# A change to a kernel

A Trainium2 kernel in Tile for eight cores. Each change is traced through the code before it is run; then its result is given, and at the end why.

## The inputs

From the reference program:

~~~python
kernel_name = 'mk_decoder_postln_d1_seqx_r4_ecc4c3'
~~~

The reference program's inputs, by name, type and shape, before any split over the cores:

~~~text
x: bfloat16 [32, 256, 256]
ctx_1024: bfloat16 [32, 120, 256]
fside_1xSxS2_0: bfloat16 [1, 256, 120]
L0_attn_Wq: bfloat16 [256, 256]
L0_attn_Wk: bfloat16 [16, 256]
L0_attn_Wv: bfloat16 [16, 256]
L0_xattn_W1: bfloat16 [256, 256]
L0_xattn_b1: bfloat16 [256]
L0_xattn_W2: bfloat16 [256, 256]
L0_xattn_b2: bfloat16 [256]
L0_ffn_Wg: bfloat16 [8, 256]
L0_ffn_W1: bfloat16 [8, 1024, 256]
L0_ffn_b1: bfloat16 [8, 1024]
L0_ffn_Wo: bfloat16 [256, 512]
L0_ffn_bo: bfloat16 [256]
~~~

## The kernel

This version passes the check below. Lines that stand in the diff are not repeated here, as marked.

~~~python
import concourse.bass as bass
import concourse.tile as tile
from concourse import mybir
BF = mybir.dt.bfloat16
F32 = mybir.dt.float32
ALU = mybir.AluOpType
# ... lines 7 to 15 stand in the diff
        "x": (MESH, None, None),
        "ctx_1024": (MESH, None, None),
        "L0_ffn_W1": (MESH, None, None),
        "L0_ffn_b1": (MESH, None),
    }
def kernel(tc, ins, outs):
    nc = tc.nc
    x, ctxd, fside = ins["x"], ins["ctx_1024"], ins["fside_1xSxS2_0"]
    out = outs[0]
    from contextlib import ExitStack
    with ExitStack() as es:
        cp = es.enter_context(tc.sbuf_pool(name="cp", bufs=1))
# ... lines 28 to 34 stand in the diff
            nc.sync.dma_start(out=x_n[b][:], in_=x[b].rearrange("(t p) d -> p t d", p=128))
        wq_n = cp.tile([128, 2, 256], BF, name="wq_n")
        nc.scalar.dma_start(out=wq_n[:], in_=ins["L0_attn_Wq"].rearrange("(t p) d -> p t d", p=128))
        wkv_n = cp.tile([32, 256], BF, name="wkv_n")
        nc.scalar.dma_start(out=wkv_n[0:16, :], in_=ins["L0_attn_Wk"][:, :])
        nc.scalar.dma_start(out=wkv_n[16:32, :], in_=ins["L0_attn_Wv"][:, :])
        w1x = cp.tile([128, 2, 256], BF, name="w1x")
        nc.sync.dma_start(out=w1x[:], in_=ins["L0_xattn_W1"].rearrange("(t p) d -> p t d", p=128))
        w2x = cp.tile([128, 2, 256], BF, name="w2x")
        nc.sync.dma_start(out=w2x[:], in_=ins["L0_xattn_W2"].rearrange("(t p) d -> p t d", p=128))
        ctx_n = cp.tile([120, 4, 256], BF, name="ctx_n")
        nc.sync.dma_start(out=ctx_n[:], in_=ctxd.rearrange("b j d -> j b d"))
        fs = cp.tile([128, 2, 120], BF, name="fs")
        nc.sync.dma_start(out=fs[:], in_=fside[0].rearrange("(t p) j -> p t j", p=128))
        w1f = cp.tile([128, 8, 256], BF, name="w1f")
        nc.sync.dma_start(out=w1f[:], in_=ins["L0_ffn_W1"][0].rearrange("(k p) d -> p k d", p=128))
        wo_n = cp.tile([128, 2, 512], BF, name="wo_n")
        nc.sync.dma_start(out=wo_n[:], in_=ins["L0_ffn_Wo"].rearrange("(t p) d -> p t d", p=128))
        wg_n = cp.tile([8, 256], BF, name="wg_n")
        nc.sync.dma_start(out=wg_n[:], in_=ins["L0_ffn_Wg"][:, :])
        b1x = cp.tile([128, 2], BF, name="b1x")
        b2x = cp.tile([128, 2], BF, name="b2x")
        with nc.allow_non_contiguous_dma(reason="bias columns"):
            nc.sync.dma_start(out=b1x[:], in_=ins["L0_xattn_b1"].rearrange("(t p) -> p t", p=128))
            nc.sync.dma_start(out=b2x[:], in_=ins["L0_xattn_b2"].rearrange("(t p) -> p t", p=128))
        bo_b = cp.tile([128, 256], BF, name="bo_b")
        nc.sync.dma_start(out=bo_b[:], in_=ins["L0_ffn_bo"][:].partition_broadcast(128))
        idf = cp.tile([128, 128], F32, name="idf")
        nc.gpsimd.memset(idf[:], 0.0)
        nc.gpsimd.affine_select(out=idf[:], in_=idf[:], pattern=[[-1, 128]], compare_op=ALU.not_equal,
                                fill=1.0, base=0, channel_multiplier=1)
        ident = cp.tile([128, 128], BF, name="ident")
        nc.vector.tensor_copy(ident[:], idf[:])
        negh = cp.tile([128, 8], F32, name="negh")
        nc.gpsimd.memset(negh[:], -0.5)
        upper = cp.tile([128, 128], BF, name="upper")
        nc.gpsimd.memset(upper[:], 1.0)
        nc.gpsimd.affine_select(out=upper[:], in_=upper[:], pattern=[[1, 128]], compare_op=ALU.is_gt,
                                fill=0.0, base=0, channel_multiplier=-1)
        ones = cp.tile([128, 128], BF, name="ones")
        nc.gpsimd.memset(ones[:], 1.0)
        one8 = cp.tile([128, 8], F32, name="one8")
        nc.gpsimd.memset(one8[:], 1.0)
# ... lines 78 to 92 stand in the diff
        p = pm.tile([128, 2, 256], BF, name="p_t", tag="m")
        for kt in range(2):
            for mt in range(2):
                T(p[:, kt, mt * 128:(mt + 1) * 128], wq_n[:, mt, kt * 128:(kt + 1) * 128])
        nc.scalar.copy(wqT[:], p[:])
        wvT = cp.tile([128, 2, 16], BF, name="wvT")
        wkz = cp.tile([128, 2, 2, 4, 32], BF, name="wkz")
        nc.vector.memset(wkz[:], 0.0)
        p = pm.tile([128, 2, 32], BF, name="p_t", tag="m")
        for kt in range(2):
            T(p[:, kt, :], wkv_n[:, kt * 128:(kt + 1) * 128])
        nc.vector.tensor_copy(wvT[:], p[:, :, 16:32])
        for e in range(2):
            for kt in range(2):
                nc.vector.tensor_copy(wkz[:, kt, e, :, 16 * e:16 * e + 16],
                                      p[:, kt, 0:16].unsqueeze(1).to_broadcast([128, 4, 16]))
        xT = [cp.tile([128, 2, 256], BF, name=f"xT{b}") for b in range(4)]
        qT = [cp.tile([128, 2, 256], BF, name=f"qT{b}") for b in range(4)]
        kT = [cp.tile([128, 2, 256], BF, name=f"kT{b}") for b in range(4)]
        va = [cp.tile([128, 2, 17], BF, name=f"va{b}") for b in range(4)]
        def qkv(b):
            p = pm.tile([128, 2, 256], BF, name="p_t", tag="m")
            for kt in range(2):
# ... lines 116 to 127 stand in the diff
                    nc.tensor.matmul(p[:, e, :], wkz[:, kt, e].rearrange("p a b -> p (a b)"), xT[b][:, kt, :],
# ... lines 129 to 156 stand in the diff
                for kt in range(2):
                    s = pbig.tile([128, 4, 256], F32, name="s", tag="big")
                    for e in range(2):
                        for gi in range(2):
                            r = 32 * (g0 + gi)
                            nc.tensor.matmul(s[:, 2 * gi + e, :],
                                             kT[b][r:r + 32, e, kt * 128:(kt + 1) * 128],
                                             qT[b][r:r + 32, mt, :], start=True, stop=True)
# ... lines 165 to 182 stand in the diff
        def xprep():
            w2T = cp.tile([128, 2, 256], BF, name="w2T")
            p = pm.tile([128, 2, 256], BF, name="p_t", tag="m")
            for kt in range(2):
# ... lines 187 to 192 stand in the diff
                for m in range(2):
# ... lines 194 to 199 stand in the diff
                for m in range(2):
# ... lines 201 to 206 stand in the diff
                for m in range(2):
                    nc.tensor.matmul(p[:, ot:ot + 1], w2T[:, m, ot * 128:(ot + 1) * 128], b1x[:, m:m + 1],
                                     start=m == 0, stop=m == 1)
# ... lines 210 to 221 stand in the diff
                for kt in range(2):
# ... lines 223 to 234 stand in the diff
                                 start=ot == 0, stop=ot == 1)
            for t in range(2):
                nc.vector.scalar_tensor_tensor(mb[:, :, t, :], p[:], 1.0 / 16,
                                               fs[:, t, :].unsqueeze(1).to_broadcast([128, 4, 120]),
                                               ALU.mult, ALU.add)
        wall = cp.tile([128, 8, 2048], BF, name="wall")
        wgT = cp.tile([128, 2, 8], BF, name="wgT")
# ... lines 242 to 268 stand in the diff
                    T(p[:, k, t * 128:(t + 1) * 128], wo_n[:, t, k * 128:(k + 1) * 128])
            nc.vector.tensor_copy(woT[:], p[:])
        def transpose_tokens(dst, src):
            p = pm.tile([128, 2, 256], BF, name="p_t", tag="m")
            for kt in range(2):
# ... lines 274 to 282 stand in the diff
            p = pm.tile([128, 2, 120], F32, name="p_t", tag="m")
            for t in range(2):
# ... lines 285 to 290 stand in the diff
            nc.vector.tensor_reduce(nm[:], s2[:], axis=AX.X, op=ALU.max, negate=True)
            P2 = wp.tile([128, 2, 120], BF, name="P2")
            sm = sp.tile([128, 2], F32, name="sm")
# ... lines 294 to 299 stand in the diff
            for t in range(2):
# ... lines 301 to 329 stand in the diff
            for t in range(2):
# ... lines 331 to 336 stand in the diff
            nc.vector.tensor_tensor(oh[:], iota8[:].unsqueeze(1).to_broadcast([128, 2 * TG, 8]),
                                    fi[:].rearrange("p k t -> p (k t)").unsqueeze(2).to_broadcast([128, 2 * TG, 8]),
                                    ALU.is_equal)
            ohs = wp.tile([128, TG, 8], BF, name="ohs")
            nc.vector.tensor_tensor(ohs[:], oh[:, 0:TG, :], oh[:, TG:2 * TG, :], ALU.add)
            p = pm.tile([128, TG + 1, 8], F32, name="p_t", tag="m")
            nc.tensor.matmul(p[:, 0:TG, :].rearrange("p a b -> p (a b)"), upper[:],
                             ohs[:].rearrange("p a b -> p (a b)"),
                             start=True, stop=False, skip_group_check=True)
            for t in range(TG):
# ... lines 347 to 355 stand in the diff
            nc.vector.tensor_tensor(base[:], inc[:], cnt[:], ALU.subtract)
            slot = sp.tile([128, TG, 8], F32, name="slot")
            nc.vector.tensor_tensor(slot[:], p[:, 0:TG, :], base[:].unsqueeze(1).to_broadcast([128, TG, 8]), ALU.add)
            pr = sp.tile([128, 2, TG, 8], F32, name="pr")
            nc.vector.tensor_tensor(pr[:], oh[:].rearrange("p (k t) e -> p k t e", k=2),
                                    slot[:].unsqueeze(1).to_broadcast([128, 2, TG, 8]), ALU.mult)
# ... lines 362 to 374 stand in the diff
            nc.scalar.activation(eg[:], d[:], ACTF.Exp)
            zs = sp.tile([128, TG], F32, name="zs")
            nc.vector.tensor_reduce(zs[:], eg[:], axis=AX.X, op=ALU.add)
            us = sp.tile([128, TG], F32, name="us")
            nc.vector.tensor_tensor(us[:], eg[:, :, 0], eg[:, :, 1], ALU.add)
            dn = sp.tile([128, TG], F32, name="dn")
            nc.vector.scalar_tensor_tensor(dn[:], zs[:], 1e-9, us[:], ALU.mult, ALU.add)
            rd = sp.tile([128, TG], F32, name="rd")
            nc.vector.reciprocal(rd[:], dn[:])
            nc.vector.scalar_tensor_tensor(wts[g][:], eg[:, :, 0:2], 0.5, rd[:].unsqueeze(2).to_broadcast([128, TG, 2]),
# ... lines 385 to 411 stand in the diff
                                      reason="all scatters land first")
        wflat = wall[:].rearrange("p e f -> p (e f)")
        def expert(g, v):
            p = pm.tile([128, 2, 128], BF, name="p_t", tag="m")
# ... lines 416 to 461 stand in the diff
                inc = cc.remote_dma_broadcast_einops(every[b][:], res[b][:].rearrange("p a b -> p (a b)"),
                                                     remote_sem=recv, repeat="R p f -> S p R f")
                cc.wait_inc(recv, inc, acquire=[every[b][:]])
            for t in range(2):
# ... lines 466 to 500 stand in the diff
~~~

## The check

Each version is built for the chip and then run in the instruction-level simulator with its race detector on. The run must end, and the outputs must be finite and agree with the reference within bounds. A version can fail by a data race, a semaphore race, a deadlock, NaN or inf, wrong values, a read of memory that it has not written, or a refusal by the build. The simulator fills memory that was never written with NaN and refuses most reads of bytes that still belong to an earlier tile. Tile gives a tile its slot at its first write; tiles of one tag take their slots in the order in which the code first writes them, while other ready work may be reordered; a deadlock over slots is found when the kernel is built.

## Change 1, to the kernel above

~~~diff
--- before.py
+++ after.py
@@ -7,9 +7,10 @@
 ACTF = mybir.ActivationFunctionType
 AX = mybir.AxisListType
 ALL = [list(range(8))]
-TG = 4
-NH = 4 * TG + 8
-NV = NH // 2
+GROUPS = [[0, 1], [2, 3]]
+TGS = [2 * len(bs) for bs in GROUPS]
+NVS = [2 * t + 7 for t in TGS]
+GOF = {b: (g, 2 * i) for g, bs in enumerate(GROUPS) for i, b in enumerate(bs)}
 MESH = ("core_a", "core_b", "hbm")
 def input_shard_spec():
     return {
@@ -28,7 +29,7 @@
         wp = es.enter_context(tc.sbuf_pool(name="wp", bufs=2))
         sp = es.enter_context(tc.sbuf_pool(name="sp", bufs=4))
         pbig = es.enter_context(tc.psum_pool(name="pbig", bufs=2))
-        po = es.enter_context(tc.psum_pool(name="po", bufs=2))
+        po = es.enter_context(tc.psum_pool(name="po", bufs=1))
         pm = es.enter_context(tc.psum_pool(name="pm", bufs=2))
         x_n = [cp.tile([128, 2, 256], BF, name=f"x_n{b}") for b in range(4)]
         for b in range(4):
@@ -78,15 +79,14 @@
         iota8 = cp.tile([128, 8], F32, name="iota8")
         nc.gpsimd.iota(iota8[:], pattern=[[1, 8]], base=0, channel_multiplier=0,
                        allow_small_or_imprecise_dtypes=True)
-        iota64 = cp.tile([1, NH], F32, name="iota64")
-        nc.gpsimd.iota(iota64[:], pattern=[[64, NH]], base=0, channel_multiplier=0,
+        iotat = cp.tile([1, max(NVS)], F32, name="iotat")
+        nc.gpsimd.iota(iotat[:], pattern=[[128, max(NVS)]], base=0, channel_multiplier=0,
                        allow_small_or_imprecise_dtypes=True)
-        xg = [cp.tile([128, NV, 256], BF, name=f"xg{g}") for g in range(2)]
+        xg = [cp.tile([128, NVS[g], 256], BF, name=f"xg{g}") for g in range(2)]
         nc.gpsimd.memset(xg[1][:], 0.0)
-        Xs = [nc.dram_tensor(f"Xs{g}", [NV * 128, 256], BF).ap() for g in range(2)]
-        Ys = [nc.dram_tensor(f"Ys{g}", [NV * 128, 256], BF).ap() for g in range(2)]
-        for g in range(2):
-            nc.sync.dma_start(out=Xs[g].rearrange("(p v) d -> p (v d)", p=128), in_=xg[1][:].rearrange("p v d -> p (v d)"))
+        Xs = [nc.dram_tensor(f"Xs{g}", [NVS[g] * 128, 256], BF).ap() for g in range(2)]
+        Ys = [nc.dram_tensor(f"Ys{g}", [NVS[g] * 128, 512], BF).ap() for g in range(2)]
+        xg = [cp.tile([128, NVS[g], 256], BF, name=f"xg{g}") for g in range(2)]
         def T(dst, src):
             nc.tensor.transpose(dst, src, ident[0:src.shape[0], 0:src.shape[0]])
         wqT = cp.tile([128, 2, 256], BF, name="wqT")
@@ -116,12 +116,14 @@
                 for t in range(2):
                     T(p[:, kt, t * 128:(t + 1) * 128], x_n[b][:, t, kt * 128:(kt + 1) * 128])
             nc.vector.tensor_copy(xT[b][:], p[:])
+            yield
             p = pm.tile([128, 2, 256], F32, name="p_t", tag="m")
             for mt in range(2):
                 for kt in range(2):
                     nc.tensor.matmul(p[:, mt, :], wqT[:, kt, mt * 128:(mt + 1) * 128], xT[b][:, kt, :],
                                      start=kt == 0, stop=kt == 1)
             nc.scalar.copy(qT[b][:], p[:])
+            yield
             p = pm.tile([128, 2, 256], F32, name="p_t", tag="m")
             for e in range(2):
                 for kt in range(2):
@@ -129,28 +131,41 @@
                                      start=kt == 0, stop=kt == 1)
             nc.vector.tensor_copy(kT[b][:], p[:])
             nc.vector.memset(va[b][:, :, 16:17], 1.0)
+            yield
             p = pm.tile([128, 2, 16], F32, name="p_t", tag="m")
             for t in range(2):
                 for kt in range(2):
                     nc.tensor.matmul(p[:, t, :], xT[b][:, kt, t * 128:(t + 1) * 128], wvT[:, kt, :],
                                      start=kt == 0, stop=kt == 1)
             nc.vector.tensor_copy(va[b][:, :, 0:16], p[:])
-        def ln(z, outp):
+        def ln(z, outp, last=None):
             st = sp.tile([128, 2, 6], F32, name="st")
             mv = sp.tile([128, 2, 2], F32, name="mv")
             for t in range(2):
                 nc.vector.bn_stats(st[:, t, :], z[:, t, :])
                 nc.vector.bn_aggr(mv[:, t, :], st[:, t, :])
+            rs = sp.tile([128, 2], F32, name="rs")
             ve = sp.tile([128, 2], F32, name="ve")
-            nc.gpsimd.tensor_scalar(ve[:], mv[:, :, 1], 1e-5, None, ALU.add)
-            rs = sp.tile([128, 2], F32, name="rs")
+            nc.vector.tensor_scalar(ve[:], mv[:, :, 1], 1e-5, None, ALU.add)
             nc.gpsimd.tensor_tensor(rs[:], ve[:], negh[:, 0:2], ALU.pow)
-            for t in range(2):
-                nc.vector.tensor_scalar(outp[:, t, :], z[:, t, :], mv[:, t, 0:1], rs[:, t:t + 1],
+            n = 256 if last is None else 255
+            for t in range(2):
+                nc.vector.tensor_scalar(outp[:, t, 0:n], z[:, t, 0:n], mv[:, t, 0:1], rs[:, t:t + 1],
                                         ALU.subtract, ALU.mult)
+            if last is not None:
+                for t in range(2):
+                    nc.gpsimd.tensor_scalar(last[:, t:t + 1], z[:, t, 255:256], mv[:, t, 0:1], rs[:, t:t + 1],
+                                            ALU.subtract, ALU.mult)
         x1 = [cp.tile([128, 2, 256], BF, name=f"x1_{b}") for b in range(4)]
         def attention(b):
-            o = [po.tile([128, 16, 17], F32, name="o", tag="o") for t in range(2)]
+            o = [po.tile([128, 16, 17], F32, name=f"o{t}", tag=f"o{t}") for t in range(2)]
+            def pv(hg, Ps):
+                for hh in range(4):
+                    for t in range(2):
+                        for kt in range(2):
+                            nc.tensor.matmul(o[t][:, hg * 4 + hh, :], Ps[kt][:, hh, t * 128:(t + 1) * 128],
+                                             va[b][:, kt, :], start=kt == 0, stop=kt == 1)
+            prev = None
             for hg in range(4):
                 mt, g0 = hg // 2, 2 * (hg % 2)
                 Ps = []
@@ -165,18 +180,21 @@
                     P = wp.tile([128, 4, 256], BF, name="P", bufs=4)
                     nc.scalar.activation(P[:], s[:], ACTF.Exp, scale=0.25)
                     Ps.append(P)
-                for hh in range(4):
-                    for t in range(2):
-                        for kt in range(2):
-                            nc.tensor.matmul(o[t][:, hg * 4 + hh, :], Ps[kt][:, hh, t * 128:(t + 1) * 128],
-                                             va[b][:, kt, :], start=kt == 0, stop=kt == 1)
+                    yield
+                if prev is not None:
+                    pv(hg - 1, prev)
+                prev = Ps
+            yield
+            pv(3, prev)
+            yield
             z = wp.tile([128, 2, 256], F32, name="z1")
             for t in range(2):
                 r = sp.tile([128, 16], F32, name="r16")
                 nc.vector.reciprocal(r[:], o[t][:, :, 16])
                 nc.vector.tensor_tensor(z[:, t, :].rearrange("p (h d) -> p h d", d=16), o[t][:, :, 0:16],
                                         r[:].unsqueeze(2).to_broadcast([128, 16, 16]), ALU.mult)
-            nc.gpsimd.tensor_tensor(z[:], z[:], x_n[b][:], ALU.add)
+                nc.gpsimd.tensor_tensor(z[:, t, :], z[:, t, :], x_n[b][:, t, :], ALU.add)
+            yield
             ln(z, x1[b])
         G = cp.tile([128, 2, 480], BF, name="G")
         mb = cp.tile([128, 4, 2, 120], F32, name="mb")
@@ -187,6 +205,7 @@
                 for mt in range(2):
                     T(p[:, kt, mt * 128:(mt + 1) * 128], w2x[:, mt, kt * 128:(kt + 1) * 128])
             nc.vector.tensor_copy(w2T[:], p[:])
+            yield
             wcT = cp.tile([128, 2, 256], BF, name="wcT")
             p = pm.tile([128, 2, 256], F32, name="p_t", tag="m")
             for it in range(2):
@@ -194,6 +213,7 @@
                     nc.tensor.matmul(p[:, it, :], w1x[:, m, it * 128:(it + 1) * 128], w2T[:, m, :],
                                      start=m == 0, stop=m == 1)
             nc.vector.tensor_copy(wcT[:], p[:])
+            yield
             wc = cp.tile([128, 2, 256], BF, name="wc")
             p = pm.tile([128, 2, 256], F32, name="p_t", tag="m")
             for ot in range(2):
@@ -201,6 +221,7 @@
                     nc.tensor.matmul(p[:, ot, :], w2T[:, m, ot * 128:(ot + 1) * 128], w1x[:, m, :],
                                      start=m == 0, stop=m == 1)
             nc.vector.tensor_copy(wc[:], p[:])
+            yield
             bc = cp.tile([128, 2], F32, name="bc")
             p = pm.tile([128, 2], F32, name="p_t", tag="m")
             for ot in range(2):
@@ -210,12 +231,14 @@
             nc.vector.tensor_tensor(bc[:], p[:], b2x[:], ALU.add)
             bcr = cp.tile([128, 2, 128], BF, name="bcr")
             nc.vector.tensor_copy(bcr[:], bc[:].unsqueeze(2).to_broadcast([128, 2, 128]))
+            yield
             ctxT = cp.tile([128, 2, 480], BF, name="ctxT")
             for kt in range(2):
                 p = pm.tile([128, 480], BF, name="p_t", tag="m")
                 for b in range(4):
                     T(p[:, b * 120:(b + 1) * 120], ctx_n[:, b, kt * 128:(kt + 1) * 128])
                 nc.vector.tensor_copy(ctxT[:, kt, :], p[:])
+            yield
             kpT = cp.tile([128, 2, 480], BF, name="kpT")
             for ot in range(2):
                 p = pm.tile([128, 480], F32, name="p_t", tag="m")
@@ -223,12 +246,14 @@
                     nc.tensor.matmul(p[:], wcT[:, kt, ot * 128:(ot + 1) * 128], ctxT[:, kt, :],
                                      start=kt == 0, stop=kt == 1)
                 nc.vector.tensor_scalar(kpT[:, ot, :], p[:], bc[:, ot:ot + 1], None, ALU.add)
+            yield
             for it in range(2):
                 p = pm.tile([128, 480], F32, name="p_t", tag="m")
                 for ot in range(2):
                     nc.tensor.matmul(p[:], wc[:, ot, it * 128:(it + 1) * 128], kpT[:, ot, :],
                                      start=ot == 0, stop=ot == 1)
                 nc.vector.tensor_scalar(G[:, it, :], p[:], 1.0 / 16, None, ALU.mult)
+            yield
             p = pm.tile([128, 4, 120], F32, name="p_t", tag="m")
             for ot in range(2):
                 nc.tensor.matmul(p[:].rearrange("p b j -> p (b j)"), bcr[:, ot, :], kpT[:, ot, :],
@@ -242,27 +267,28 @@
         woT = cp.tile([128, 4, 256], BF, name="woT")
         def fprep():
             w1c = cp.tile([128, 8, 256], BF, name="w1c")
-            for k in range(8):
-                nc.vector.tensor_tensor(w1c[:, k, :], w1f[:, k, :], w1f[:, k, 255:256].to_broadcast([128, 256]),
-                                        ALU.subtract)
+            nc.gpsimd.tensor_tensor(w1c[:], w1f[:], w1f[:, :, 255:256].to_broadcast([128, 8, 256]), ALU.subtract)
             mine = cp.tile([128, 2, 1024], BF, name="mine")
             for kt in range(2):
                 p = pm.tile([128, 8, 128], BF, name="p_t", tag="m")
                 for k in range(8):
                     T(p[:, k, :], w1c[:, k, kt * 128:(kt + 1) * 128])
                 nc.vector.tensor_copy(mine[:, kt, :], p[:].rearrange("p a b -> p (a b)"))
+                yield
             nc.sync.dma_start(out=mine[127:128, 1, :], in_=ins["L0_ffn_b1"][:, :])
             with tc.collective(replica_groups=ALL, shared_outs=[wall[:]], sems=1) as cc:
                 (recv,) = cc.sems
                 inc = cc.remote_dma_broadcast_einops(wall[:], mine[:].rearrange("p a b -> p (a b)"),
                                                      remote_sem=recv, repeat="R p f -> S p R f")
                 cc.wait_inc(recv, inc, acquire=[wall[:]])
+            yield
             wgc = cp.tile([8, 256], BF, name="wgc")
             nc.vector.tensor_tensor(wgc[:], wg_n[:], wg_n[:, 255:256].to_broadcast([8, 256]), ALU.subtract)
             p = pm.tile([128, 2, 8], BF, name="p_t", tag="m")
             for kt in range(2):
                 T(p[:, kt, :], wgc[:, kt * 128:(kt + 1) * 128])
             nc.vector.tensor_copy(wgT[:], p[:])
+            yield
             p = pm.tile([128, 4, 256], BF, name="p_t", tag="m")
             for k in range(4):
                 for t in range(2):
@@ -274,9 +300,10 @@
                 for t in range(2):
                     T(p[:, kt, t * 128:(t + 1) * 128], src[:, t, kt * 128:(kt + 1) * 128])
             nc.vector.tensor_copy(dst[:], p[:])
-        x2 = [cp.tile([128, 2, 256], BF, name=f"x2_{b}") for b in range(4)]
-        xs = [cp.tile([128, 2, 256], BF, name=f"xs_{b}") for b in range(4)]
-        xsT = [cp.tile([128, 2, 256], BF, name=f"xsT_{b}") for b in range(4)]
+        xs = [cp.tile([128, 2, 256], BF, name=f"xs{b}") for b in range(4)]
+        l255 = [cp.tile([128, 2], F32, name=f"l255_{b}") for b in range(4)]
+        for b in range(4):
+            nc.gpsimd.memset(xs[b][:, :, 255:256], 1.0)
         def xattn(b):
             x1T = wp.tile([128, 2, 256], BF, name="x1T")
             transpose_tokens(x1T, x1[b])
@@ -285,6 +312,7 @@
                 for kt in range(2):
                     nc.tensor.matmul(p[:, t, :], x1T[:, kt, t * 128:(t + 1) * 128],
                                      G[:, kt, b * 120:(b + 1) * 120], start=kt == 0, stop=kt == 1)
+            yield
             s2 = wp.tile([128, 2, 120], F32, name="s2")
             nc.vector.tensor_tensor(s2[:], p[:], mb[:, b], ALU.add)
             nm = sp.tile([128, 2], F32, name="nm")
@@ -294,6 +322,7 @@
             for t in range(2):
                 nc.scalar.activation(P2[:, t, :], s2[:, t, :], ACTF.Exp, bias=nm[:, t:t + 1],
                                      accum_out=sm[:, t:t + 1])
+            yield
             rm = sp.tile([128, 2], F32, name="rm")
             nc.vector.reciprocal(rm[:], sm[:])
             pt = pm.tile([120, 2, 128], BF, name="p_t", tag="m")
@@ -301,29 +330,33 @@
                 T(pt[:, t, :], P2[:, t, :])
             P2T = wp.tile([120, 2, 128], BF, name="P2T")
             nc.vector.tensor_copy(P2T[:], pt[:])
+            yield
             p = pm.tile([128, 2, 256], F32, name="p_t", tag="m")
             for t in range(2):
                 nc.tensor.matmul(p[:, t, :], P2T[:, t, :], ctx_n[:, b, :], start=True, stop=True)
+            yield
             z = wp.tile([128, 2, 256], F32, name="z2")
             for t in range(2):
                 nc.vector.scalar_tensor_tensor(z[:, t, :], p[:, t, :], rm[:, t:t + 1], x1[b][:, t, :],
                                                ALU.mult, ALU.add)
-            ln(z, x2[b])
-            nc.gpsimd.tensor_copy(xs[b][:, :, 0:255], x2[b][:, :, 0:255])
-            nc.gpsimd.memset(xs[b][:, :, 255:256], 1.0)
-            transpose_tokens(xsT[b], xs[b])
+            xsT = wp.tile([128, 2, 256], BF, name="xsT")
+            ln(z, xs[b], last=l255[b])
+            yield
+            transpose_tokens(xsT, xs[b])
+            yield
+            gate(b, xsT)
         x2b = [cp.tile([128, 2, 256], F32, name=f"x2b{b}") for b in range(4)]
-        m8 = [cp.tile([128, TG, 8], F32, name=f"m8_{g}") for g in range(2)]
-        mi = [cp.tile([128, TG, 8], mybir.dt.uint32, name=f"mi{g}") for g in range(2)]
-        wts = [cp.tile([128, TG, 2], F32, name=f"wts{g}") for g in range(2)]
-        posi = [cp.tile([128, 2, TG], mybir.dt.uint32, name=f"posi{g}") for g in range(2)]
-        emap = [cp.tile([1, NH], mybir.dt.int32, name=f"emap{g}") for g in range(2)]
-        def gate(b):
-            g, t0 = b // 2, 2 * (b % 2)
+        m8 = [cp.tile([128, TGS[g], 8], F32, name=f"m8_{g}") for g in range(2)]
+        mi = [cp.tile([128, TGS[g], 8], mybir.dt.uint32, name=f"mi{g}") for g in range(2)]
+        wts = [cp.tile([128, TGS[g], 2], F32, name=f"wts{g}") for g in range(2)]
+        posi = [cp.tile([128, 2, TGS[g]], mybir.dt.uint32, name=f"posi{g}") for g in range(2)]
+        emap = [cp.tile([1, NVS[g]], mybir.dt.int32, name=f"emap{g}") for g in range(2)]
+        def gate(b, xsT):
+            g, t0 = GOF[b]
             p = pm.tile([128, 2, 8], F32, name="p_t", tag="m")
             for t in range(2):
                 for kt in range(2):
-                    nc.tensor.matmul(p[:, t, :], xsT[b][:, kt, t * 128:(t + 1) * 128], wgT[:, kt, :],
+                    nc.tensor.matmul(p[:, t, :], xsT[:, kt, t * 128:(t + 1) * 128], wgT[:, kt, :],
                                      start=kt == 0, stop=kt == 1)
             lg = sp.tile([128, 2, 8], F32, name="lg")
             nc.vector.tensor_copy(lg[:], p[:])
@@ -331,6 +364,7 @@
                 nc.vector.max(m8[g][:, t0 + t, :], lg[:, t, :])
                 nc.vector.max_index(mi[g][:, t0 + t, :], m8[g][:, t0 + t, :], lg[:, t, :])
         def route(g):
+            TG, NV = TGS[g], NVS[g]
             fi = sp.tile([128, 2, TG], F32, name="fi")
             nc.vector.tensor_copy(fi[:], mi[g][:, :, 0:2].rearrange("p t k -> p k t"))
             oh = wp.tile([128, 2 * TG, 8], BF, name="oh")
@@ -347,9 +381,9 @@
                 nc.tensor.matmul(p[:, t + 1:, :], ones[:], ohs[:, t:t + 1, :].to_broadcast([128, TG - t, 8]),
                                  start=False, stop=t == TG - 1, skip_group_check=True)
             c0 = sp.tile([128, 8], F32, name="c0")
-            nc.vector.tensor_scalar(c0[:], p[:, TG, :], 31.5, 536870912.0, ALU.add, ALU.add)
+            nc.vector.tensor_scalar(c0[:], p[:, TG, :], 63.5, 1073741824.0, ALU.add, ALU.add)
             cnt = sp.tile([128, 8], F32, name="cnt")
-            nc.vector.tensor_scalar(cnt[:], c0[:], -536870912.0, None, ALU.add)
+            nc.vector.tensor_scalar(cnt[:], c0[:], -1073741824.0, None, ALU.add)
             inc = sp.tile([128, 8], F32, name="inc")
             nc.vector.tensor_tensor_scan(inc[:], one8[:], cnt[:], 0.0, ALU.mult, ALU.add)
             base = sp.tile([128, 8], F32, name="base")
@@ -362,13 +396,14 @@
             pf = sp.tile([128, 2, TG], F32, name="pf")
             nc.vector.tensor_reduce(pf[:], pr[:], axis=AX.X, op=ALU.add)
             nc.vector.tensor_copy(posi[g][:], pf[:])
-            ge = sp.tile([1, NH, 8], F32, name="ge")
-            nc.vector.tensor_tensor(ge[:], iota64[:].unsqueeze(2).to_broadcast([1, NH, 8]),
-                                    inc[0:1, :].unsqueeze(1).to_broadcast([1, NH, 8]), ALU.is_ge)
-            ef = sp.tile([1, NH], F32, name="ef")
+            ge = sp.tile([1, NV, 8], F32, name="ge", bufs=2)
+            nc.vector.tensor_tensor(ge[:], iotat[:, 0:NV].unsqueeze(2).to_broadcast([1, NV, 8]),
+                                    inc[0:1, :].unsqueeze(1).to_broadcast([1, NV, 8]), ALU.is_ge)
+            ef = sp.tile([1, NV], F32, name="ef")
             nc.vector.tensor_reduce(ef[:], ge[:], axis=AX.X, op=ALU.add)
             nc.vector.tensor_scalar(emap[g][:], ef[:], 7.0, 2048.0, ALU.min, ALU.mult)
         def weights(g):
+            TG = TGS[g]
             d = sp.tile([128, TG, 8], F32, name="d8")
             nc.vector.tensor_tensor(d[:], m8[g][:], m8[g][:, :, 0:1].to_broadcast([128, TG, 8]), ALU.subtract)
             eg = sp.tile([128, TG, 8], F32, name="eg")
@@ -385,27 +420,30 @@
                                            ALU.mult, ALU.mult)
             sc = sp.tile([128, TG], F32, name="sc")
             nc.vector.tensor_tensor(sc[:], us[:], rd[:], ALU.mult)
-            for bb in range(2):
+            for bb, b in enumerate(GROUPS[g]):
                 for t in range(2):
-                    b = 2 * g + bb
-                    nc.vector.scalar_tensor_tensor(x2b[b][:, t, :], bo_b[:], sc[:, 2 * bb + t:2 * bb + t + 1],
-                                                   x2[b][:, t, :], ALU.mult, ALU.add)
+                    q = sc[:, 2 * bb + t:2 * bb + t + 1]
+                    nc.vector.scalar_tensor_tensor(x2b[b][:, t, 0:255], bo_b[:, 0:255], q, xs[b][:, t, 0:255],
+                                                   ALU.mult, ALU.add)
+                    nc.vector.scalar_tensor_tensor(x2b[b][:, t, 255:256], bo_b[:, 255:256], q, l255[b][:, t:t + 1],
+                                                   ALU.mult, ALU.add)
         def dispatch(g):
+            TG, NV = TGS[g], NVS[g]
             scat = []
             for tt in range(TG):
                 for k in range(2):
                     d = nc.gpsimd.indirect_dma_start(
                         out=Xs[g][:, :],
                         out_offset=bass.IndirectOffsetOnAxis(ap=posi[g][:, k, tt:tt + 1], axis=0),
-                        in_=xs[2 * g + tt // 2][:, tt % 2, :], in_offset=None,
+                        in_=xs[GROUPS[g][tt // 2]][:, tt % 2, :], in_offset=None,
                         bounds_check=NV * 128 - 1, oob_is_err=False)
                     for o in scat:
                         tc.declare_no_dep(d.ins, o, reason="slots of two pairs differ")
                     scat.append(d.ins)
-            n = NV // 3
-            for c in range(3):
-                ld = nc.sync.dma_start(out=xg[g][:, c * n:(c + 1) * n, :],
-                                       in_=Xs[g].rearrange("(v p) d -> p v d", p=128)[:, c * n:(c + 1) * n, :])
+            cuts = [0, NV // 4, NV // 2, NV]
+            for c0, c1 in zip(cuts, cuts[1:]):
+                ld = nc.sync.dma_start(out=xg[g][:, c0:c1, :],
+                                       in_=Xs[g].rearrange("(v p) d -> p v d", p=128)[:, c0:c1, :])
                 for o in scat:
                     tc.add_manual_dep(ld.ins, o.name,
                                       mybir.DependencyInfo(mybir.DependencyClass.Sync, mybir.DependencyReason.DATA),
@@ -416,46 +454,47 @@
             for kt in range(2):
                 T(p[:, kt, :], xg[g][:, v, kt * 128:(kt + 1) * 128])
             xgT = wp.tile([128, 2, 128], BF, name="xgT")
-            nc.vector.tensor_copy(xgT[:], p[:])
-            h = pbig.tile([128, 2, 4, 128], F32, name="h", tag="big")
-            for s in range(2):
-                off = nc.values_load(emap[g][0:1, 2 * v + s:2 * v + s + 1], engines=[mybir.EngineType.PE],
-                                     min_val=0, max_val=7 * 2048,
-                                     skip_runtime_bounds_check_because="the map is clamped to the last expert")
-                for c in (4, 5, 6, 7, 0, 1, 2, 3):
-                    for kt in range(2):
-                        nc.tensor.matmul(h[:, c // 4, c % 4, s * 64:(s + 1) * 64],
-                                         wflat[:, kt * 1024 + c * 128:kt * 1024 + c * 128 + 7 * 2048 + 128][:, bass.ds(off, 128)],
-                                         xgT[:, kt, s * 64:(s + 1) * 64], start=kt == 0, stop=kt == 1)
-            th = wp.tile([128, 4, 128], BF, name="th")
-            nc.scalar.activation(th[:], h[:, 1], ACTF.Tanh, scale=0.5)
-            u = wp.tile([128, 4, 128], BF, name="u")
-            nc.vector.scalar_tensor_tensor(u[:], th[:], 1.0, h[:, 0], ALU.add, ALU.mult)
-            eo = po.tile([128, 256], F32, name="eo", tag="o")
-            for k in range(4):
-                nc.tensor.matmul(eo[:], u[:, k, :], woT[:, k, :], start=k == 0, stop=k == 3)
-            y = wp.tile([128, 256], BF, name="y", bufs=4)
-            nc.scalar.copy(y[:], eo[:])
-            nc.sync.dma_start(out=Ys[g][v * 128:(v + 1) * 128, :], in_=y[:])
+            nc.scalar.copy(xgT[:], p[:])
+            h = pbig.tile([128, 2, 512], F32, name="h", tag="big")
+            off = nc.values_load(emap[g][0:1, v:v + 1], engines=[mybir.EngineType.PE],
+                                 min_val=0, max_val=7 * 2048,
+                                 skip_runtime_bounds_check_because="the map is clamped to the last expert")
+            for c in (1, 0):
+                for kt in range(2):
+                    w0 = kt * 1024 + c * 512
+                    nc.tensor.matmul(h[:, c, :], xgT[:, kt, :],
+                                     wflat[:, w0:w0 + 7 * 2048 + 512][:, bass.ds(off, 512)],
+                                     start=kt == 0, stop=kt == 1)
+            th = wp.tile([128, 512], BF, name="th")
+            nc.scalar.activation(th[:], h[:, 1, :], ACTF.Tanh, scale=0.5)
+            u = wp.tile([128, 512], BF, name="u", bufs=4)
+            nc.vector.scalar_tensor_tensor(u[:], th[:], 1.0, h[:, 0, :], ALU.add, ALU.mult)
+            nc.sync.dma_start(out=Ys[g][v * 128:(v + 1) * 128, :], in_=u[:])
         res = [cp.tile([128, 2, 256], BF, name=f"res{b}") for b in range(4)]
         every = [cp.tile([128, 8, 512], BF, name=f"every{b}") for b in range(4)]
         def combine(b):
-            g = b // 2
+            g, t0 = GOF[b]
             z = wp.tile([128, 2, 256], F32, name="z3")
             for t in range(2):
-                tt = 2 * (b % 2) + t
-                cs = []
+                tt = t0 + t
+                gt = pbig.tile([128, 4, 128], F32, name="gt", tag="big")
                 for k in range(2):
-                    c = wp.tile([128, 256], BF, name="cg", bufs=8)
+                    c = wp.tile([128, 512], BF, name="cg", bufs=4)
                     nc.gpsimd.indirect_dma_start(
                         out=c[:], out_offset=None, in_=Ys[g][:, :],
                         in_offset=bass.IndirectOffsetOnAxis(ap=posi[g][:, k, tt:tt + 1], axis=0),
-                        bounds_check=NV * 128 - 1, oob_is_err=False)
-                    cs.append(c)
-                nc.vector.scalar_tensor_tensor(z[:, t, :], cs[0][:], wts[g][:, tt, 0:1], x2b[b][:, t, :],
-                                               ALU.mult, ALU.add)
-                nc.vector.scalar_tensor_tensor(z[:, t, :], cs[1][:], wts[g][:, tt, 1:2], z[:, t, :],
-                                               ALU.mult, ALU.add)
+                        bounds_check=NVS[g] * 128 - 1, oob_is_err=False)
+                    dg = wp.tile([128, 128], BF, name="dg")
+                    nc.vector.tensor_scalar(dg[:], ident[:], wts[g][:, tt, k:k + 1], None, ALU.mult)
+                    for m in range(4):
+                        nc.tensor.matmul(gt[:, m, :], c[:, m * 128:(m + 1) * 128], dg[:],
+                                         start=(k == 0 and m == 0), stop=k == 1, skip_group_check=True)
+                gts = wp.tile([128, 4, 128], BF, name="gts")
+                nc.scalar.copy(gts[:], gt[:])
+                p = pm.tile([128, 256], F32, name="p_t", tag="m")
+                for k in range(4):
+                    nc.tensor.matmul(p[:], gts[:, k, :], woT[:, k, :], start=k == 0, stop=k == 3)
+                nc.vector.tensor_tensor(z[:, t, :], p[:], x2b[b][:, t, :], ALU.add)
             ln(z, res[b])
             with tc.collective(replica_groups=ALL, shared_outs=[every[b][:]], sems=1) as cc:
                 (recv,) = cc.sems
@@ -466,35 +505,42 @@
                 nc.sync.dma_start(
                     out=out.rearrange("(r b) (t p) d -> b t p r d", b=4, p=128)[b, t],
                     in_=every[b][:, :, t * 256:(t + 1) * 256])
-        qkv(0)
-        fprep()
-        qkv(1)
-        attention(0)
-        xprep()
-        xattn(0)
-        gate(0)
-        qkv(2)
-        attention(1)
-        xattn(1)
-        gate(1)
-        route(0)
-        dispatch(0)
-        qkv(3)
-        attention(2)
-        xattn(2)
-        gate(2)
+        def steps(gen):
+            for _ in gen:
+                yield
+        def run(gen):
+            for _ in gen:
+                pass
+        def chain(*gens):
+            for gen in gens:
+                yield from gen
+        def each(fn, *args):
+            for a in args:
+                fn(*a)
+                yield
+        def weave(main, side, ratio):
+            acc = 0.0
+            for _ in main:
+                acc += ratio
+                while acc >= 1:
+                    acc -= 1
+                    next(side, None)
+            run(side)
+        run(qkv(0))
+        weave(attention(0), chain(fprep(), qkv(1), xprep()), 1.5)
+        weave(attention(1), chain(xattn(0), qkv(2)), 1)
+        weave(attention(2), chain(xattn(1), each(route, (0,)), each(dispatch, (0,)), qkv(3)), 1)
         weights(0)
-        attention(3)
-        xattn(3)
-        gate(3)
+        weave(attention(3), chain(xattn(2), each(expert, *[(0, v) for v in range(4)])), 1)
+        weave(xattn(3), each(expert, *[(0, v) for v in range(4, 8)]), 0.7)
         route(1)
         dispatch(1)
-        for v in range(NV):
+        for v in range(8, NVS[0]):
             expert(0, v)
         weights(1)
         for b in range(2):
             combine(b)
-        for v in range(NV):
+        for v in range(NVS[1]):
             expert(1, v)
         for b in range(2, 4):
             combine(b)
~~~

### Trace

1. The diff, hunk by hunk.
 - Constants: `TG`, `NH` and `NV` become `TGS = [4, 4]`, `NVS = [15, 15]` and `GOF`.
 - `po` goes to `bufs=1`.
 - `iota64` becomes `iotat`, stepping 128. `xg` has 15 blocks and is built twice. `Ys` rows widen to 512. The loop that wrote `Xs[g]` from `xg[1]` is gone.
 - `qkv`, `attention`, `xprep`, `fprep` and `xattn` become generators. `ln` gets a `last` output. `attention` uses tags `o0`/`o1` and delays `pv` by one head group.
 - `fprep` moves the subtraction to GpSimd. `x2` and the four `xsT` tiles go; `l255` is new.
 - `gate` takes `xsT`. `route` rounds to 128. `weights` reads `xs` and `l255`. `dispatch` loads `xg` in pieces cut at 0, 3, 7, 15.
 - `expert` puts tokens on output partitions and stores `u`. `combine` gathers 512 columns, weights them through `dg`, then multiplies by `woT`. The main order is woven.

2. Block count. A group has 4 token tiles × 128 × 2 = 1024 pairs over 8 experts. The sum of ceil(c/128) is at most 8 + 7 = 15, which equals `NVS`. Rounding: near 2^30 the fp32 step is 128. For c = 0, 63.5 rounds to 0; c = 1 gives 64.5, hence 128; c = 128 gives 191.5, hence 128; c = 129 gives 192.5, hence 256. Positions stay below 1920, the row count of `Xs`.

3. PSUM. `s` is 4·256·4 = 4096 bytes, 2 banks, twice: 4. `o0` and `o1` are 1088 bytes, one bank each: 2. `pm` adds 2. The total is 8 of 8. `h` is also 4096 bytes, with each 512-column matmul filling exactly one bank. `gt` is 2048 bytes, one bank.

4. Does `gt` accumulate correctly with one start? `start=(k == 0 and m == 0)` clears the bits of the whole bank on all quadrants. The k = 0 writes for m = 1..3 meet clear bits and overwrite; the k = 1 writes add. The Trainium skill's PSUM page describes this as one of the two working idioms when columns are disjoint, and here m selects disjoint 128-column ranges.

5. Can slots jam? In `attention`, head group 0 creates two `P`, group 1 creates two more, and then `pv(0, prev)` runs. Group 2 reuses group 0's slots, whose readers are already written. The last trip ends with `pv(3, prev)`. With `bufs=4` this fits. For tag `m`, `xattn` holds one `p` across a yield, and in `weave(xattn(3), ...)` at most one `expert` step comes between at ratio 0.7, needing one more slot that its own copy frees. Two slots suffice. `o0` of `attention(1)` follows the reads of `attention(0)`, whose generator is exhausted first.

6. Are producers written before consumers in the woven order? `weave` drains its side at the end with `run(side)`. So `fprep`, `qkv(1)` and `xprep` finish before `attention(1)` and `xattn(0)`. `route` of group 0 follows `xattn(1)` in the chain, so both of its `gate` calls are done. `qkv(3)` finishes before `attention(3)`. `each(route, (0,))` unpacks to `route(0)`.

7. Last column. `ln` with `last` writes columns 0 to 254 of `xs`; column 255 holds 1.0 from the early memset. `l255` receives the true value and `weights` uses it for column 255. Every byte of `x2b` has a writer.

8. Expert slices. The largest `w0` is 1024 + 512 = 1536; plus 7·2048 + 512 this is 16384, the width of `wflat`. Chunk c = 1 covers columns 512 to 1023, the former chunks 4 to 7 used for Tanh. This agrees.

9. The duplicate `xg`. The first list is used only by `nc.gpsimd.memset(xg[1][:], 0.0)`. The second list reuses the names in a `bufs=1` pool, so if the name is the tag the new `xg1` takes the slot once the memset is done. That memset no longer supplies anything: its zeros were previously carried into `Xs[g]` by the removed `nc.sync.dma_start(out=Xs[g]...`.

10. Who now writes `Xs` before `dispatch` reads it? The only remaining writer is the indirect scatter, at rows `posi`: exactly 1024 distinct rows of 1920. At least 896 rows per group are never written: the padding after each expert's count and any blocks past the last expert. The load reads `Xs[g].rearrange("(v p) d -> p v d", p=128)[:, c0:c1, :]` for all 15 blocks. No line fills the rest, so those rows hold the simulator's NaN.

11. Where does it go? Trip v = 0 transposes 128 rows of `xg[g]`; a middle trip does the same for another expert's tail; v = 14 reads a block that is wholly unwritten unless all 15 are needed. `T` passes them into `p`, then `xgT`, `h`, Tanh, `u` and `Ys`. In `h`, each token is its own output partition, so with a pure pass-through transpose NaN stays in padding rows, which `combine` never gathers. If the transpose is calculated as a product with the identity, 0·NaN spreads to every token in the block. Either way NaN runs through `h`, `th` and `u`, on every schedule, since 1024 of 1920 is independent of timing.

12. Weighing. Space, PSUM, routing arithmetic and order close. The certain fault is the lost fill of `Xs`: it reads never-written DRAM, and its visible effect is NaN in `xg`, the transpose and the expert matmuls. The fill with NaN makes non-finite values on the way the likeliest first report; a report as an unwritten read is the near alternative. A pass would require the run to tolerate NaN confined to padding rows.

Verdict before the run: it produces NaN or inf (chance of passing: 10 in 100).

### Result

The version produced NaN or inf.

~~~text
concourse.bass_interp.WorkerFailure: Worker process crashed during simulation: 1 (exit code 1), 2 (exit code 1), 3 (exit code 1), 4 (exit code 1), 5 (exit code 1), 6 (exit code 1), 7 (exit code 1), 8 (exit code 1)
Worker 1 raised bass_rust.NonfiniteError: Xs0 has 30976 nan elements, 31.510416666666668%
(The other workers' errors are in this exception's `raised`, and on stderr.)
~~~

## Trying a fix

Step 10 found it. The 31.51 per cent makes `Xs0`'s checked piece 98304 elements, `xg` blocks 0 to 2; 30976 NaN elements are 121 unscattered rows. Both `Xs[g]` need zeros before scattering, so the removed loop returns in place of the duplicate `xg`, still sourced from the zeroed `xg[1]`.

~~~diff
--- before.py
+++ after.py
@@ -87,5 +87,6 @@
         Xs = [nc.dram_tensor(f"Xs{g}", [NVS[g] * 128, 256], BF).ap() for g in range(2)]
         Ys = [nc.dram_tensor(f"Ys{g}", [NVS[g] * 128, 512], BF).ap() for g in range(2)]
-        xg = [cp.tile([128, NVS[g], 256], BF, name=f"xg{g}") for g in range(2)]
+        for g in range(2):
+            nc.sync.dma_start(out=Xs[g].rearrange("(p v) d -> p (v d)", p=128), in_=xg[1][:].rearrange("p v d -> p (v d)"))
         def T(dst, src):
             nc.tensor.transpose(dst, src, ident[0:src.shape[0], 0:src.shape[0]])
~~~

Both sides of each fill hold 15 blocks of 128 by 256, so every row of `Xs` is written before the scatters, and padding rows become zeros that give zero in `u`. Tile orders fill before scatter, as in the passing version. No tile is added. The remaining risk is a fault in the new `expert` or `combine`, which the run had not been shown to reach; their bank clearing and slices look sound. Chance of passing: 89 in 100.

The patched version passed the check.

The run confirms that filling both `Xs[g]` before the scatters leaves the simulator nothing to refuse, and that the new `expert` and `combine` pass. The patch cures the read of unwritten rows and adds only the order that a fill needs; the patched version was not run on a chip. `dispatch(1)`'s load into `xg[1]` waits for both fills to read it. A fill from each `xg[g]`, zeroed first, should also do. Dropping the duplicate `xg` was not tested alone.

## Why change 1 failed

The deciding rule is the stated check: memory that was never written holds NaN. A scatter writes only the rows its indices name, while the load takes whole blocks, padding included. Before the change, the fill from the zeroed `xg[1]` gave every row of both `Xs[g]` a value first.

On a chip only the checker objects, as far as the printed code shows (not run): padding rows hold leftovers, each token has its own row of `h`, and `combine` gathers only rows named by `posi`. Whether a leftover NaN could spread through the transpose stays open.

The trace in hindsight. Step 10 decided it, and step 9 had already named the removed loop.

Step 11's "NaN runs through `h`, `th` and `u`, on every schedule" is false: the message names `Xs0`, so the run stopped before any of those was reported. Step 12's "visible effect is NaN in `xg`, the transpose and the expert matmuls" is false in the same way.

Step 5's "The last trip ends with `pv(3, prev)`" is false: the trip `hg = 3` ends with `pv(2, prev)`, and `pv(3, prev)` stands after the loop. The count of `P` slots is unaffected.

Step 9 guessed with "if the name is the tag". The first result settles only that the build accepted the second `xg`; the patched version drops that list, so it settles nothing more. The report came as a non-finite value, as step 12 thought likeliest.

To carry over. When a change removes an initial fill of a scatter destination, count the distinct rows the scatter writes against the rows the later load reads, padding included.
